# A change to a kernel

A Trainium2 kernel in raw Bass. Each change is traced through the code before it is run; then its result is given, and at the end why.

## The inputs

From the reference program:

~~~python
kernel_name = 'mk_macaron_d4_jaxref_r8_46a4c3'
~~~

The reference program's inputs, by name, type and shape:

~~~text
L0_attn_x: float32 [2, 1024, 128]
L0_attn_log_A: float32 [128]
L0_attn_B_w: float32 [128, 128]
L0_attn_B_b: float32 [128]
L0_attn_C_w: float32 [128, 128]
L0_attn_C_b: float32 [128]
L0_ffn_cn_w1: float32 [128, 128]
L0_ffn_cn_b1: float32 [128]
L0_ffn_cn_w2: float32 [128, 64]
L0_ffn_cn_b2: float32 [64]
L0_ffn_cn_w3: float32 [64, 32]
L0_ffn_cn_b3: float32 [32]
L0_ffn_cn_w4: float32 [32, 1]
L0_ffn_cn_b4: float32 [1]
L0_ffn_gc_w1: float32 [128, 64]
L0_ffn_gc_b1: float32 [64]
L0_ffn_gc_w2: float32 [64, 32]
L0_ffn_gc_b2: float32 [32]
L0_ffn_gc_w3: float32 [32, 1]
L0_ffn_gc_b3: float32 [1]
L0_ffn_adaptive_range: float32 [1]
L1_attn_Wq: float32 [128, 128]
L1_attn_bq: float32 [128]
L1_attn_Wk: float32 [128, 128]
L1_attn_bk: float32 [128]
L1_attn_Wv: float32 [128, 128]
L1_attn_bv: float32 [128]
L1_attn_Wo: float32 [128, 128]
L1_attn_bo: float32 [128]
L1_ffn_router_w: float32 [128, 8]
L1_ffn_up_w: float32 [7, 128, 512]
L1_ffn_gate_w: float32 [7, 128, 512]
L1_ffn_down_w: float32 [7, 512, 128]
L1_ffn_shared_up_w: float32 [128, 512]
L1_ffn_shared_gate_w: float32 [128, 512]
L1_ffn_shared_down_w: float32 [512, 128]
L2_attn_norm_w: float32 [128]
L2_attn_norm_b: float32 [128]
L2_attn_qkv_w: float32 [384, 128]
L2_attn_qkv_b: float32 [384]
L2_attn_proj_w: float32 [128, 128]
L2_attn_proj_b: float32 [128]
L2_ffn_w1_w: float32 [512, 128]
L2_ffn_w1_s: float32 [512]
L2_ffn_w2_w: float32 [512, 128]
L2_ffn_w2_s: float32 [512]
L2_ffn_h1_w: float32 [512, 512]
L2_ffn_h1_s: float32 [512]
L2_ffn_h2_w: float32 [512, 512]
L2_ffn_h2_s: float32 [512]
L2_ffn_w3_w: float32 [128, 512]
L2_ffn_w3_s: float32 [128]
L3_attn_norm1_w: float32 [128]
L3_attn_norm2_w: float32 [128]
L3_attn_g_wq: float32 [128, 128]
L3_attn_g_kv_down: float32 [128, 32]
L3_attn_g_k_up: float32 [32, 32]
L3_attn_g_v_up: float32 [32, 32]
L3_attn_g_wo: float32 [128, 128]
L3_attn_l_wq: float32 [128, 128]
L3_attn_l_wk: float32 [128, 32]
L3_attn_l_wv: float32 [128, 32]
L3_attn_l_wo: float32 [128, 128]
L3_ffn_Wg: float32 [128, 32]
L3_ffn_W1: float32 [32, 128, 64]
L3_ffn_W2: float32 [32, 64, 128]
L3_ffn_W3: float32 [32, 128, 64]
L3_ffn_Ws1: float32 [128, 128]
L3_ffn_Ws2: float32 [128, 128]
L3_ffn_Ws3: float32 [128, 128]
~~~

## The kernel

This version passes the check below. Parts that the changes do not touch are left out, as marked.

~~~python
from contextlib import ExitStack
import numpy as np
import concourse.bass as bass
from concourse import mybir
ALU = mybir.AluOpType
ACT = mybir.ActivationFunctionType
AX = mybir.AxisListType
F32 = mybir.dt.float32
BF16 = mybir.dt.bfloat16
U16 = mybir.dt.uint16
I32 = mybir.dt.int32
P = 128
D = 128
# ... lines 14 to 17 left out
NC = N // CH
TPC = CH // P
# ... lines 20 to 53 left out
    def chain(self, ins):
        self.after(self.did(ins))
class Core:
    def __init__(self, nc, ctx):
        self.nc, self.ctx = nc, ctx
# ... lines 59 to 71 left out
        self.psum = ctx.enter_context(nc.psum_tensor("psum", [P, 8, CH], F32))
    def sb(self, ctx, name, shape, dt=F32):
        return ctx.enter_context(self.nc.sbuf_tensor(name, shape, dt))
# ... lines 75 to 93 left out
class LayerNorm:
    BANKS = (6, 7)
    def __init__(self, core, ctx, tag, banks=BANKS, ahead=0, call=None):
# ... lines 97 to 109 left out
    def join(self, v, c):
        if self.call is None:
            return
        k = self.k
        v.wait_ge(k.routed_in[c], 16 * (self.call + 1))
        tiles = slice(TPC * c, TPC * (c + 1))
        v.tensor_tensor(k.x[:, tiles, :], k.x[:, tiles, :], k.routed[:, tiles, :], ALU.add).then_inc(self.joined, 1)
# ... lines 117 to 126 left out
    def normalise(self, v, c):
        k = self.k
        v.wait_ge(self.var_ready, TPC * (c + 1 - self.ahead))
        v.wait_ge(self.rstd_ready, c + 1 - self.ahead)
        for t in range(TPC * c, TPC * (c + 1)):
            v.tensor_scalar(k.xn[:, t, :], k.x[:, t, :], k.meanvar[:, t, 0:1], k.rstd[:, t:t + 1],
                            ALU.subtract, ALU.mult).then_inc(self.xn_ready, 1)
# ... lines 134 to 147 left out
    def tensor(self, pe, c):
        k = self.k
        if c >= 2:
            pe.wait_ge(self.xnT_ready, c - 1)
        for t in range(TPC):
            if c >= self.ahead:
                pe.wait_ge(self.xn_ready, TPC * (c - self.ahead) + t + 1)
            ins = pe.transpose(k.psum[:, self.banks[c % len(self.banks)], t * P:(t + 1) * P], k.xn[:, TPC * c + t, :], k.c("ident"))
        ins.then_inc(self.turned, 1)
# ... lines 157 to 160 left out
class Ahead:
    def __init__(self, core, ctx, tag, src, dst, behind=None, rms_eps=None, grow=None, eps=LN_EPS):
        self.k, self.src, self.dst, self.behind, self.rms_eps = core, src, dst, behind, rms_eps
        self.grow, self.eps = grow, eps
        if rms_eps:
            self.square = core.sb(ctx, tag + "square", [P, NT])
# ... lines 167 to 182 left out
    def normalise(self, v, c):
        k = self.k
        v.wait_ge(self.var_ready, TPC * (c + 1))
        v.wait_ge(self.rstd_ready, c + 1)
        for t in range(TPC * c, TPC * (c + 1)):
            if self.rms_eps:
                ins = v.tensor_scalar(self.dst[:, t, :], self.src[:, t, :], k.rstd[:, t:t + 1], None, ALU.mult)
            else:
                ins = v.tensor_scalar(self.dst[:, t, :], self.src[:, t, :], k.meanvar[:, t, 0:1], k.rstd[:, t:t + 1], ALU.subtract, ALU.mult)
            ins.then_inc(self.xn_ready, 1)
    def pool(self, g, c):
# ... lines 194 to 197 left out
        if self.rms_eps:
            mean = k.meanvar[:, a:b, 0]
            g.tensor_tensor(self.square[:, a:b], mean, mean, ALU.mult).then_inc(self.square_step, 1)
            g.wait_ge(self.square_step, 2 * c + 1)
            g.tensor_tensor(self.square[:, a:b], self.square[:, a:b], var, ALU.add).then_inc(self.square_step, 1)
# ... lines 203 to 210 left out
class FrontNorm:
    def __init__(self, core, ctx, tag, on_scalar=False, places=PLACES):
# ... lines 213 to 248 left out
    def vector(self, v, p):
# ... lines 250 to 252 left out
        for t in self.tiles(p):
            v.tensor_scalar(k.xn[:, t, :], k.x[:, t, :], k.meanvar[:, t, 0:1], k.rstd[:, t:t + 1],
                            ALU.subtract, ALU.mult).then_inc(self.xn_ready, 1)
    def scalar(self, act, p):
        k = self.k
        act.wait_ge(self.rstd_ready, p + 1)
        for t in self.tiles(p):
            act.activation(k.xn[:, t, :], k.x[:, t, :], ACT.Identity, bias=self.minus[:, t:t + 1],
                           scale=k.rstd[:, t:t + 1]).then_inc(self.xn_ready, 1)
    def turn(self, pe, p, bank):
        k = self.k
        for i, t in enumerate(self.tiles(p)):
            pe.wait_ge(self.xn_ready, TPC * p + i + 1)
            ins = pe.transpose(k.psum[:, bank, i * P:(i + 1) * P], k.xn[:, t, :], k.c("ident"))
        ins.then_inc(self.turned, 1)
# ... lines 268 to 299 left out
def front_stage(core, w0, w0_in, w0_rest, first, later, tag):
    nc = core.nc
    CYCLES = 3
    PAIRS = NC // 2
# ... lines 304 to 312 left out
    with ExitStack() as ctx:
# ... lines 314 to 394 left out
        def _(v):
# ... lines 396 to 399 left out
            def numbers():
                v.wait_ge(core.const_in, 16)
                s.chain(v.tensor_reduce(behind[:, :], core.c("earlier"), AX.X, ALU.add))
                v.tensor_scalar(core.xn_row[:, :, D], core.c("block_start")[:, 0:NT], behind[:, 0:1], float(P), ALU.subtract, ALU.add).then_inc(core.numbered, 1)
                v.tensor_scalar(core.spare[:, :], core.c("block_start"), behind[:, 0:1], float(N + 2 * P - 1), ALU.subtract, ALU.add).then_inc(core.numbered, 1)
# ... lines 405 to 417 left out
            def part_sum(call, p):
                v.wait_ge(norms[2 * call].xnT_ready, p + 1)
                v.tensor_reduce(ctx_sum[:, p:p + 1], out(p), AX.X, ALU.add).then_inc(sum_ready, 1)
# ... lines 421 to 439 left out
            def join(call, p):
                v.wait_ge(back, call * NC + p + 1)
                v.scalar_tensor_tensor(x_of(p), core.psum[:, TAIL_BANK[p], :], 0.5, x_of(p), ALU.mult, ALU.add).then_inc(joined, 1)
# ... lines 443 to 548 left out
        def _(pe):
# ... lines 550 to 561 left out
            def layer3(cyc, q):
                a, _ = L0_COLS["cn_w3"]
                pe.wait_ge(hid2_ready, cyc * PAIRS + q + 1)
# ... lines 565 to 567 left out
            def layer4(cyc, q):
                a, n = L0_COLS["cn_w4"]
                pe.wait_ge(hid3_ready, cyc * PAIRS + q + 1)
# ... lines 571 to 693 left out
        def _(act):
# ... lines 695 to 710 left out
            def gelu3(cyc, q):
                act.wait_ge(l3_out, cyc * PAIRS + q + 1)
                act.activation(hid3[:, q, :], core.psum[0:64, L3_BANK + q, :], ACT.Gelu, bias=w("cn_b3", 64)).then_inc(hid3_ready, 1)
            def tanh4(cyc, q):
                for p in (2 * q, 2 * q + 1):
                    act.wait_ge(l4_out, cyc * NC + p + 1)
                    act.activation(gate[:, p, :], core.psum[:, p, :], ACT.Tanh, bias=half_b[:, 0:1], scale=0.5).then_inc(gate_ready, 1)
# ... lines 718 to 757 left out
            act.activation(decay[:, :], w("log_A"), ACT.Tanh, scale=0.5).then_inc(decay_ready, 1)
# ... lines 759 to 785 left out
def top1_stage(core, ahead, w1, w1_in, dram_experts, shared, shared_in, sorted_x, routed_y, cleared, scattered, returned, call, tag, later=False, last_work=None):
    nc = core.nc
    E, HT = 8, 4
# ... lines 789 to 799 left out
    with ExitStack() as ctx:
        ln = LayerNorm(core, ctx, tag, ahead=ahead)
# ... lines 802 to 964 left out
            def turn(k):
                pe.wait_ge(rows_in[group_of[k]], 16)
                if k:
                    pe.wait_ge(rowsT_ready, k)
                pe.transpose(core.psum[:, TURN, 0:P], rows[:, k, 0:D], core.c("ident")).then_inc(turn_pe, 1)
# ... lines 970 to 1032 left out
        def _(v):
# ... lines 1034 to 1040 left out
            v.tensor_tensor(logit[:, :, :], lp, wide(most[:, :]), ALU.subtract).then_inc(shifted, 1)
# ... lines 1042 to 1125 left out
            def join(c):
                v.wait_ge(core.routed_in[c], 16 * (call + 1))
                tiles = slice(TPC * c, TPC * (c + 1))
                v.tensor_tensor(core.x[:, tiles, :], core.x[:, tiles, :], core.routed[:, tiles, :], ALU.add).then_inc(joined, 1)
# ... lines 1130 to 1141 left out
def mlp_stage(core, w2, w2_in, tag, ahead, norms, call=None):
# ... lines 1143 to 1145 left out
    PAIRS = ((0, 1), (3, 2))
# ... lines 1147 to 1158 left out
    with ExitStack() as ctx:
        ln = LayerNorm(core, ctx, tag, ahead=ahead, call=call)
# ... lines 1161 to 1175 left out
        summed = core.sem(ctx, tag + "summed")
# ... lines 1177 to 1204 left out
        def _(g):
# ... lines 1206 to 1208 left out
            for layer, name in enumerate(("h1T", "h2T")):
# ... lines 1210 to 1212 left out
                g.tensor_tensor(s3, a11, a21, ALU.subtract).then_inc(joint_ready, 1)
                g.wait_ge(joint_ready, 4 * layer + 1)
                g.tensor_tensor(s2, s1, a11, ALU.subtract).then_inc(joint_ready, 1)
                g.wait_ge(joint_ready, 4 * layer + 3)
                g.tensor_tensor(s4, a12, s2, ALU.subtract).then_inc(joint_ready, 1)
# ... lines 1218 to 1221 left out
        def _(act):
            act.wait_ge(w2_in, 16)
            ln.scalar(act, 0)
            for c in range(NC):
                for j in range(HT):
# ... lines 1227 to 1232 left out
                    act.activation(gate[:, n % 2, :], core.psum[:, GATE[n % 2], :], ACT.Silu, scale=w("s1", j)).then_inc(silu_ready, 1)
            def keep(u, p, which, read_by):
                for j in range(HALF):
                    act.wait_ge(product_pe, multiplied(u, p, j))
                    if u and read_by is not None:
                        act.wait_ge(summed, sum_of(u - 1, read_by, j))
                    dst = kept[:, which, j, :] if which < 2 else result(u, HALF + j, 1)
                    act.activation(dst, core.psum[:, BANK_A + j, :], ACT.Copy).then_inc(kept_ready, 1)
            def gelu(u, row, side, which=None):
                scale = ("sh1", "sh2")[u // 2]
                for j in range(HALF):
# ... lines 1244 to 1247 left out
                    else:
                        act.wait_ge(summed, sum_of(u, which, j))
                        src = dst
                    act.activation(dst, src, ACT.Gelu, scale=w(scale, HALF * row + j)).then_inc(gelu_ready, 1)
# ... lines 1252 to 1260 left out
        def _(pe):
# ... lines 1262 to 1293 left out
            for u in range(UNITS):
# ... lines 1295 to 1305 left out
                for j in range(HALF):
                    if u:
                        pe.wait_ge(summed, sum_of(u - 1, C11, j))
# ... lines 1309 to 1320 left out
                for j in range(HALF):
                    if u:
                        pe.wait_ge(summed, sum_of(u - 1, C21, j))
# ... lines 1324 to 1331 left out
                for j in range(HALF):
                    pe.wait_ge(summed, sum_of(u, C22, j))
# ... lines 1334 to 1338 left out
        def _(v):
# ... lines 1340 to 1349 left out
            def part(u, t, k):
                left, right = ((source(u, k, 1), source(u, k, 0)), (source(u, HALF + k, 1), apart[:, T1, k, :]),
                               (source(u, HALF + k, 1), source(u, k, 1)), (source(u, HALF + k, 0), apart[:, T2, k, :]))[t]
                if t in (T2, T4):
                    v.wait_ge(apart_ready, parted(u, T1 if t == T2 else T2, k))
                if u:
                    v.wait_ge(product_pe, multiplied(u - 1, (P5, P6, P7, P4)[t], 1))
                v.tensor_tensor(apart[:, t, k, :], left, right, ALU.subtract).then_inc(apart_ready, 1)
# ... lines 1358 to 1393 left out
            for u in range(UNITS):
                for j in range(HALF):
                    v.wait_ge(kept_ready, copied(u, 0, j))
                    v.wait_ge(product_pe, multiplied(u, P2, j))
                    v.tensor_tensor(result(u, j, 0), core.psum[:, BANK_B + j, :], kept[:, 0, j, :], ALU.add).then_inc(summed, 1)
# ... lines 1399 to 1402 left out
                for j in range(HALF):
                    v.wait_ge(kept_ready, copied(u, 2, j))
                    v.wait_ge(product_pe, multiplied(u, P7, j))
                    v.tensor_tensor(result(u, HALF + j, 1), core.psum[:, BANK_C + j, :], result(u, HALF + j, 1), ALU.add).then_inc(summed, 1)
# ... lines 1407 to 1416 left out
                for j in range(HALF):
                    v.wait_ge(kept_ready, copied(u, 1, j))
                    v.wait_ge(product_pe, multiplied(u, P4, j))
                    v.tensor_tensor(result(u, HALF + j, 0), core.psum[:, BANK_C + j, :], kept[:, 1, j, :], ALU.add).then_inc(summed, 1)
# ... lines 1421 to 1432 left out
class Norm:
    BANKS = (6, 7)
    def __init__(self, core, ctx, tag, src, dst, rms=False, eps=LN_EPS, ahead=0, grow=None):
        self.ahead, self.grow = ahead, grow
        self.k, self.src, self.dst, self.rms, self.eps = core, src, dst, rms, eps
        self.square = core.sb(ctx, tag + "square", [P, NT])
# ... lines 1439 to 1453 left out
    def normalise(self, v, c):
        k = self.k
        v.wait_ge(self.var_ready, TPC * (c + 1 - self.ahead))
        v.wait_ge(self.rstd_ready, c + 1 - self.ahead)
        for t in range(TPC * c, TPC * (c + 1)):
            if self.rms:
                ins = v.tensor_scalar(self.dst[:, t, :], self.src[:, t, :], k.rstd[:, t:t + 1], None, ALU.mult)
            else:
                ins = v.tensor_scalar(self.dst[:, t, :], self.src[:, t, :], k.meanvar[:, t, 0:1], k.rstd[:, t:t + 1],
                                      ALU.subtract, ALU.mult)
            ins.then_inc(self.xn_ready, 1)
# ... lines 1465 to 1470 left out
    def pool(self, g):
        k = self.k
        s = Steps(g, self.pool_step)
        for c in range(self.ahead, NC):
            a, b = TPC * c, TPC * (c + 1)
            g.wait_ge(self.var_ready, b - TPC * self.ahead)
            var, mean, r = k.meanvar[:, a:b, 1], k.meanvar[:, a:b, 0], k.rstd[:, a:b]
# ... lines 1478 to 1486 left out
    def tensor(self, pe, c):
        k = self.k
        if c >= 2:
            pe.wait_ge(self.xnT_ready, c - 1)
        for t in range(TPC):
            if c >= self.ahead:
                pe.wait_ge(self.xn_ready, TPC * (c - self.ahead) + t + 1)
            ins = pe.transpose(k.psum[:, self.BANKS[c % 2], t * P:(t + 1) * P], self.dst[:, TPC * c + t, :], k.c("ident"))
        ins.then_inc(self.turned, 1)
    def scalar(self, act, c, gain=1.0, bias=0.0):
        k = self.k
        act.wait_ge(self.turned, c + 1)
        act.activation(k.xnT[:, c * CH:(c + 1) * CH], k.psum[:, self.BANKS[c % 2], :], ACT.Identity, bias=bias, scale=gain).then_inc(self.xnT_ready, 1)
class Stacks:
    PARTS = 3
    GUARDS = slice(96, 96 + PARTS)
    def __init__(self, core, ctx, tag, sems, scratch, rows, key_shape, ring, ahead, pair=1):
# ... lines 1504 to 1539 left out
    def load(self, sp, n, pieces=range(5)):
# ... lines 1541 to 1544 left out
        for half in [i for i in pieces if i < HALVES]:
            q = self.scratch[0][b, half, g * HD:(g + 1) * HD, :, :].rearrange("d i t -> (d i) t")
            sp.dma_start(self.qs[0:rows, slot, half, :, :].rearrange("r h t -> r (h t)"),
                         q.unsqueeze(1).broadcast_to([parts * HD, parts, GROUP * CH])).then_inc(sem, 16)
# ... lines 1549 to 1555 left out
class LastSplit:
# ... lines 1557 to 1570 left out
    def vector(self, v, p):
        for i, step in enumerate(self.steps):
# ... lines 1573 to 1575 left out
            v.tensor_tensor(self.rest[i], self.stacks.last[i] if p == 1 else self.rest[i], self.parts[i][:, p - 1, step % 2, :],
                            ALU.subtract).then_inc(self.rest_ready[i], 1)
# ... lines 1578 to 1582 left out
class Split:
# ... lines 1584 to 1605 left out
    def vector_part(self, v, step, p, i, source):
# ... lines 1607 to 1611 left out
        v.tensor_tensor(self.rest[i][:, :], source if p == 1 else self.rest[i][:, :], self.parts[i][:, p - 1, step % 2, :],
                        ALU.subtract).then_inc(self.rest_ready[i], 1)
# ... lines 1614 to 1626 left out
class BankSplit:
# ... lines 1628 to 1639 left out
    def part(self, act, step, p, i):
        if p == 0:
            act.wait_ge(self.heads_pe[i], step + 1)
            if step >= 2:
                act.wait_ge(self.spilled[i][step % 2], 16 * (self.PARTS, self.pair)[i] * (step // 2))
        else:
            act.wait_ge(self.rest_pe[i], (self.PARTS - 1) * step + p)
        act.activation(self.parts[i][:, p, step % 2, :], self.banks[i][step % 2], ACT.Copy).then_inc(self.part_ready[i], 1)
    def subtract(self, pe, step, p, i):
        n = self.banks[i][step % 2].shape[0]
        pe.wait_ge(self.part_ready[i], self.PARTS * step + p)
        pe.matmul(self.banks[i][step % 2], self.minus[0:n, 0:n], self.parts[i][:, p - 1, step % 2, :], start=False, stop=True,
                  skip_group_check=True).then_inc(self.rest_pe[i], 1)
# ... lines 1653 to 1664 left out
HEADS, HD = 16, 8
GROUP = 4
# ... lines 1667 to 1685 left out
def rope_project_stage(core, w3, w3_in, rope, v_all, stacks, tag):
# ... lines 1687 to 1694 left out
    with ExitStack() as ctx:
        ln = LayerNorm(core, ctx, tag, banks=(NORM_BANK, V_BANK, NORM_BANK, NORM_BANK))
# ... lines 1697 to 1721 left out
        def _(pe):
# ... lines 1723 to 1739 left out
            pe.wait_ge(rope.wide_ready, 2 * GROUP)
# ... lines 1741 to 1781 left out
            def turn(c, n):
                i, turned = ORDER[n]
                v.wait_ge(qk_pe, 4 * c + n + 1)
                if c:
                    v.wait_ge(sp_.heads_pe[i], c)
                at = c * CH % T
                column = qk_bank(i, turned)
                v.scalar_tensor_tensor((cosed, sined)[turned][:, i, :], core.psum[:, qk_bank(i, turned), :], rope.bias[:, column:column + 1],
                                       rope.table[:, turned, at:at + CH], ALU.add, ALU.mult).then_inc(qk_read, 1)
# ... lines 1791 to 1847 left out
def attend_guarded_stage(core, late_load, masks, masks_in, v_all, stacks, ones, w_out, w_out_in, b_out, out, tag, norms):
# ... lines 1849 to 1855 left out
    PROBS = 4
# ... lines 1857 to 1910 left out
    with ExitStack() as ctx:
# ... lines 1912 to 1981 left out
        def _(g):
# ... lines 1983 to 1991 left out
            def split(n, half, item):
# ... lines 1993 to 1996 left out
                part = left[:, half, :]
                for p in range(PARTS):
                    g.tensor_copy(most_parts[:, half, p, :], part).then_inc(split_step, 1)
                    if p < PARTS - 1:
                        g.wait_ge(split_step, done + 2 * p + 1)
                        g.tensor_tensor(rest[:, p, :], part, most_parts[:, half, p, :], ALU.subtract).then_inc(split_step, 1)
                        g.wait_ge(split_step, done + 2 * p + 2)
                        part = rest[:, p, :]
            def mask_probs(n, b):
                g.wait_ge(probs_ready, n * UNITS + first_unit[b + 1])
                part = probs[:, (n * BLOCKS + b) % PROBS, :, 0:P]
                g.affine_select(part, part, pattern=[[0, G], [1, P]], compare_op=ALU.is_ge, fill=0.0, base=0, channel_multiplier=-1).then_inc(masked, 1)
# ... lines 2009 to 2027 left out
        def _(pe):
# ... lines 2029 to 2035 left out
            def max_unit(i, n, unit):
                qt, lo, hi, h0, heads = unit
# ... lines 2038 to 2060 left out
            def scores(n, u):
                b, h0, heads = units[u]
# ... lines 2063 to 2096 left out
            def turn(n, half):
                pe.wait_ge(o_copied, 2 * n + half + 1)
                for t in range(KPH):
                    ins = pe.transpose(core.psum[:, O_BANK[half], t * P:(t + 1) * P], o[:, half, t * P:(t + 1) * P], core.c("ident"))
                ins.then_inc(o_turned, 1)
# ... lines 2102 to 2105 left out
            def project(c, bank):
                pe.wait_ge(oT_ready, c + 1)
                for t in range(TPC):
                    ins = pe.matmul(core.psum[:, bank, t * P:(t + 1) * P], core.xnT[:, c * CH + t * P:c * CH + (t + 1) * P], w_out, start=True, stop=True)
                ins.then_inc(y_pe, 1)
# ... lines 2111 to 2140 left out
        def _(act):
            def exps(n, u):
                b, h0, heads = units[u]
# ... lines 2144 to 2149 left out
                act.activation(probs[:, (n * BLOCKS + b) % PROBS, h0:h0 + heads, 0:wide], src, ACT.Exp, scale=SCALE).then_inc(probs_ready, 1)
# ... lines 2151 to 2179 left out
        def _(v):
            def max_unit(i, n, unit):
                qt, lo, hi, h0, heads = unit
# ... lines 2183 to 2186 left out
                v.tensor_reduce(most[:, row, h0:h0 + heads, qt % KPH], src, AX.X, ALU.max).then_inc(max_read, 1)
# ... lines 2188 to 2200 left out
            def normalise(n, half):
                v.wait_ge(o_turned, 2 * n + half + 1)
                turned = core.psum[:, O_BANK[half], :].rearrange("p (t h f) -> p t h f", h=G, f=32)
                if n or half:
                    v.wait_ge(o_ready, 2 * n + half)
                v.reciprocal(sums[:, :, :], turned[:, :, :, HD]).then_inc(sums_ready, 1)
                v.wait_ge(sums_ready, 2 * n + half + 1)
                t0, a = n // GPB * KT + half * KPH, n % GPB * (G * HD)
                dst = otok[:, t0:t0 + KPH, a:a + G * HD].rearrange("p t (h d) -> p t h d", d=HD)
                v.tensor_tensor(dst, turned[:, :, :, 0:HD], sums[:, :, :].unsqueeze(3).broadcast_to([P, KPH, G, HD]), ALU.mult).then_inc(o_ready, 1)
# ... lines 2211 to 2243 left out
def attend_causal_stage(core, masks, masks_in, v_all, stacks, w_out, w_out_in, out, tag, norms):
# ... lines 2245 to 2250 left out
    PROBS = 4
# ... lines 2252 to 2271 left out
    with ExitStack() as ctx:
# ... lines 2273 to 2330 left out
        def _(pe):
            pe.wait_ge(w_out_in, 16)
            def scores(n, u):
                b, h0, heads = units[u]
# ... lines 2335 to 2368 left out
            def turn(n, half):
                pe.wait_ge(o_copied, 2 * n + half + 1)
                for t in range(KPH):
                    ins = pe.transpose(core.psum[:, O_BANK[half], t * P:(t + 1) * P], o[:, half, t * P:(t + 1) * P], core.c("ident"))
                ins.then_inc(o_turned, 1)
# ... lines 2374 to 2377 left out
            def project(c, bank):
                pe.wait_ge(oT_ready, c + 1)
                for t in range(TPC):
                    ins = pe.matmul(core.psum[:, bank, t * P:(t + 1) * P], core.xnT[:, c * CH + t * P:c * CH + (t + 1) * P], w_out, start=True, stop=True)
                ins.then_inc(y_pe, 1)
# ... lines 2383 to 2408 left out
        def _(act):
            def exps(n, u):
                b, h0, heads = units[u]
# ... lines 2412 to 2423 left out
                act.activation(probs[:, (n * BLOCKS + b) % PROBS, h0:h0 + heads, 0:wide], src, ACT.Exp, scale=SCALE).then_inc(probs_ready, 1)
# ... lines 2425 to 2439 left out
        def _(v):
# ... lines 2441 to 2445 left out
            def mask_probs(n, b):
                v.wait_ge(probs_ready, n * UNITS + first_unit[b + 1])
                part = probs[:, (n * BLOCKS + b) % PROBS, :, 0:P]
                v.tensor_tensor(part, part, keep[:, :].unsqueeze(1).broadcast_to([P, G, P]), ALU.mult).then_inc(masked, 1)
            def normalise(n, half):
                v.wait_ge(o_turned, 2 * n + half + 1)
                turned = core.psum[:, O_BANK[half], :].rearrange("p (t h f) -> p t h f", h=G, f=32)
                if n or half:
                    v.wait_ge(o_ready, 2 * n + half)
                v.reciprocal(sums[:, :, :], turned[:, :, :, HD]).then_inc(sums_ready, 1)
                v.wait_ge(sums_ready, 2 * n + half + 1)
                t0, a = n // GPB * KT + half * KPH, n % GPB * (G * HD)
                dst = otok[:, t0:t0 + KPH, a:a + G * HD].rearrange("p t (h d) -> p t h d", d=HD)
                v.tensor_tensor(dst, turned[:, :, :, 0:HD], sums[:, :, :].unsqueeze(3).broadcast_to([P, KPH, G, HD]), ALU.mult).then_inc(o_ready, 1)
# ... lines 2460 to 2469 left out
            for n in range(GROUPS):
                for b in range(BLOCKS):
# ... lines 2472 to 2488 left out
                    if (n, b - KPH) in NORM_AHEAD:
                        following.normalise(v, NORM_AHEAD[n, b - KPH])
            copy_o(GROUPS - 1, 1)
            normalise(GROUPS - 1, 1)
            v.wait_ge(y_added, NC - 1)
            following.statistics(v, NC - 2)
            following.normalise(v, NC - 2)
            add(NC - 1, O_BANK[0])
def attend_band_stage(core, masks, masks_in, v_all, stacks, window, w_out, w_out_in, out, also, tag):
# ... lines 2498 to 2500 left out
    G = GROUP
# ... lines 2502 to 2510 left out
    PROBS = 3
# ... lines 2512 to 2515 left out
    with ExitStack() as ctx:
# ... lines 2517 to 2539 left out
        tail = LastSplit(core, ctx, tag + "t_", stacks, [core.sb(ctx, f"{tag}rest{i}", [part.shape[0], CH])[:, :] for i, part in enumerate(stacks.parts)])
# ... lines 2541 to 2568 left out
        def _(pe):
# ... lines 2570 to 2611 left out
            def turn(n, half):
                pe.wait_ge(o_copied, 2 * n + half + 1)
                for t in range(KPH):
                    ins = pe.transpose(core.psum[:, O_BANK + half, t * P:(t + 1) * P], o[:, half, t * P:(t + 1) * P], core.c("ident"))
                ins.then_inc(o_turned, 1)
# ... lines 2617 to 2620 left out
            def project(c, bank):
                pe.wait_ge(oT_ready, c + 1)
                for t in range(TPC):
                    ins = pe.matmul(core.psum[:, bank, t * P:(t + 1) * P], core.xnT[:, c * CH + t * P:c * CH + (t + 1) * P], w_out, start=True, stop=True)
                ins.then_inc(y_pe, 1)
            for step in range(STEPS):
# ... lines 2627 to 2638 left out
                if step - 2 in PROJECT:
# ... lines 2640 to 2644 left out
                    project(c, Y_BANK)
# ... lines 2646 to 2652 left out
            project(NC - 2, Y_BANK)
            pe.wait_ge(o_ready, 2 * GROUPS)
            project_turn(NC - 1, 0)
            project(NC - 1, 1)
        @block.scalar
        def _(act):
# ... lines 2659 to 2667 left out
            for step in range(STEPS):
# ... lines 2669 to 2673 left out
                act.activation(probs[:, step % PROBS, :, :, :].rearrange("p i h q -> p i (h q)"), src, ACT.Exp, scale=SCALE).then_inc(probs_ready, 1)
# ... lines 2675 to 2686 left out
        def _(v):
            def normalise(n, half):
                v.wait_ge(o_turned, 2 * n + half + 1)
                turned = core.psum[:, O_BANK + half, :].rearrange("p (t h f) -> p t h f", h=G, f=32)
                if n or half:
                    v.wait_ge(o_ready, 2 * n + half)
                v.reciprocal(sums[:, :, :], turned[:, :, :, HD]).then_inc(sums_ready, 1)
                v.wait_ge(sums_ready, 2 * n + half + 1)
                t0, a = n // GPB * KT + half * KPH, n % GPB * (G * HD)
                dst = otok[:, t0:t0 + KPH, a:a + G * HD].rearrange("p t (h d) -> p t h d", d=HD)
                v.tensor_tensor(dst, turned[:, :, :, 0:HD], sums[:, :, :].unsqueeze(3).broadcast_to([P, KPH, G, HD]), ALU.mult).then_inc(o_ready, 1)
# ... lines 2698 to 2711 left out
            for step in range(STEPS):
                n, u = divmod(step, UNITS)
                v.wait_ge(probs_ready, step + 1)
                part = probs[:, step % PROBS, :, :, :].rearrange("p i h q -> p (i h) q")
                v.tensor_tensor(part, part, keep[:, :].unsqueeze(1).broadcast_to([P, PER_UNIT * G, REACH]), ALU.mult).then_inc(masked, 1)
# ... lines 2717 to 2719 left out
                if u == 0 and n:
                    normalise(n - 1, 0)
                if u == 2 and n:
                    normalise(n - 1, 1)
                if step - 3 in PROJECT:
                    add(PROJECT[step - 3], Y_BANK)
            normalise(GROUPS - 1, 0)
            normalise(GROUPS - 1, 1)
            add(NC - 2, Y_BANK)
            add(NC - 1, 1)
def channels_stage(core, w4, w4_in, xr, tag, norms):
# ... lines 2731 to 2737 left out
    with ExitStack() as ctx:
        last = LayerNorm(core, ctx, tag + "x_", ahead=NC - 1)
        ln = Norm(core, ctx, tag, core.xn, xr, ahead=NC - 1)
# ... lines 2741 to 2814 left out
        def _(act):
# ... lines 2816 to 2820 left out
            for b in range(NB):
                act.wait_ge(most_ready, b + 1)
                act.activation(prob[:, b, :], core.psum[:, S_BANK[b], 0:D], ACT.Exp, bias=most[:, b:b + 1], scale=SCALE,
# ... lines 2824 to 2828 left out
        def _(v):
# ... lines 2830 to 2832 left out
            for t in range(NT):
                if t == TPC:
                    last.normalise(v, NC - 1)
                    v.wait_ge(last.xn_ready, TPC)
                    ln.statistics(v, NC - 1)
                if t == 2 * TPC:
                    ln.normalise(v, NC - 1)
                v.wait_ge(qk_pe, t + 1)
                v.tensor_tensor(qk[:, t, :, :].rearrange("p i d -> p (i d)"), core.psum[:, t % 2, 0:2 * D], w("qk_b"), ALU.add).then_inc(qk_ready, 1)
            for b in range(NB):
                v.wait_ge(score_pe, b + 1)
                s.chain(v.tensor_reduce(most[:, b:b + 1], core.psum[:, S_BANK[b], 0:D], AX.X, ALU.max))
                v.tensor_scalar(most[:, b:b + 1], most[:, b:b + 1], -SCALE, None, ALU.mult).then_inc(most_ready, 1)
            for b in range(NB):
                v.wait_ge(exps, b + 1)
                s.chain(v.reciprocal(total[:, b:b + 1], total[:, b:b + 1]))
                v.tensor_scalar(prob[:, b, :], prob[:, b, :], total[:, b:b + 1], None, ALU.mult).then_inc(prob_ready, 1)
            for c in range(NC):
# ... lines 2851 to 2854 left out
                for norm in following:
# ... lines 2856 to 2858 left out
                    if c == 1:
                        norm.normalise(v, 0)
def top4_stage(core, ahead, w5, w5_in, dram_experts, dram_factor, tag, norm=None, last_work=None, dram_out=None):
    nc = core.nc
    E, TOP, CAPACITY = 32, 4, 4 * N * 4 // 32
    PAIRS = E // 2
    HALF = P // 2
    STEPS = NC + PAIRS * NC
# ... lines 2867 to 2878 left out
    def pair_of(n):
        return n // NC - 1 if n < BY_CHUNK else PAIRS - 2 + (n - BY_CHUNK) % 2
# ... lines 2881 to 2885 left out
    with ExitStack() as ctx:
        ln = LayerNorm(core, ctx, tag, banks=(0, 1), ahead=ahead)
# ... lines 2888 to 2899 left out
        before = core.sb(ctx, tag + "before", [P, P])
# ... lines 2901 to 2962 left out
        def _(sp):
# ... lines 2964 to 2973 left out
            sp.dma_start(shared[:, :, :], dram_experts[PAIRS]).then_inc(shared_in, 16)
# ... lines 2975 to 2983 left out
            for pair in range(PAIRS):
                if pair + FACTORS < PAIRS:
                    factors(pair + FACTORS)
                if pair + SLOTS < PAIRS:
# ... lines 2988 to 3036 left out
            def turn():
                pe.wait_ge(factor_ready, 1)
                pe.wait_ge(ranks_read, 1)
                for c in range(NC):
                    ins = pe.transpose(core.psum[:, TURNED, c * P:(c + 1) * P], factor[:, TPC * c:TPC * (c + 1), :].rearrange("p t e -> p (t e)"), core.c("ident"))
                ins.then_inc(turn_pe, 1)
# ... lines 3043 to 3106 left out
        def _(v):
            s = Steps(v, dve_step)
            v.tensor_tensor(before[:, :], core.c("earlier"), core.c("ones"), ALU.subtract).then_inc(before_set, 1)
# ... lines 3110 to 3119 left out
            v.tensor_tensor(logit[:, :, :], lp, wide(top[:, :, 0]), ALU.subtract).then_inc(shifted, 1)
# ... lines 3121 to 3123 left out
            s.chain(v.tensor_reduce(places[:, :], above[:, :, :], AX.X, ALU.add))
# ... lines 3125 to 3131 left out
            s.chain(v.tensor_reduce(total[:, :], prob[:, :, :], AX.X, ALU.add))
            s.chain(v.reciprocal(total[:, :], total[:, :]))
# ... lines 3134 to 3174 left out
            for n in range(BY_CHUNK, STEPS):
# ... lines 3176 to 3182 left out
                if c >= 0 and odd and following:
                    following.normalise(v, c)
# ... lines 3185 to 3189 left out
class TurnTable:
    TILES, KV = T // P, 4
    QK = D + KV * HD
    HN = QK // HD
    def __init__(self, core, ctx, tag, w5, kind):
        self.src = w5[:, L3_COLS[kind + "cos"][0]:L3_COLS[kind + "cos"][0] + 2 * self.TILES * HD]
        self.turn_by = core.sb(ctx, tag + "turn_by", [P, 2, self.TILES, HD * GROUP])
        self.table = core.sb(ctx, tag + "table", [P, self.TILES, 2, self.QK])
    def scalar(self, act, wide_made, nth):
        wide, n = self.turn_by, 2 * self.TILES * HD
        by_tile = self.src.unsqueeze(2).broadcast_to([P, n, GROUP])
        act.activation(wide[:, :, :, :].rearrange("p f k (d h) -> p (f k d) h", h=GROUP), by_tile, ACT.Copy).then_inc(wide_made, 1)
        act.wait_ge(wide_made, nth)
        for f in range(2):
            dst = self.table[:, :, f, :].rearrange("p k (g r) -> p k g r", r=HD * GROUP)
            act.activation(dst, wide[:, f, :, :].unsqueeze(2).broadcast_to([P, self.TILES, self.HN // GROUP, HD * GROUP]), ACT.Copy)
def gqa_project_stage(core, w5, w5_in, table, v_all, stacks, xr, kind, tag):
    nc = core.nc
    EPS = RMS_EPS
    KV = 4
    QK = D + KV * HD
# ... lines 3211 to 3215 left out
    with ExitStack() as ctx:
# ... lines 3217 to 3220 left out
            row_made = core.sem(ctx, tag + "row_made")
        else:
            ln = Norm(core, ctx, tag, core.xn, xr, rms=True, eps=RMS_EPS, ahead=NC - 1)
        PAIR = stacks.pair
        TILES = T // P
        HN = QK // HD
        WIDE = 2 * QK + VW
        sp_ = BankSplit(core, ctx, tag, [[core.psum[0:n, bank, :] for bank in banks] for n, banks in ((D, (4, 6)), (PAIR * VW, (5, 7)))], stacks)
# ... lines 3229 to 3235 stand in the diff
        early = core.sb(ctx, tag + "early", [P, 1])
        qkv_pe = core.sem(ctx, tag + "qkv_pe")
        v_ready = core.sem(ctx, tag + "v_ready")
        turned_by = core.sem(ctx, tag + "turned_by")
        dve_step = core.sem(ctx, tag + "dve_step")
        mean_ready = core.sem(ctx, tag + "mean_ready")
        root_ready = core.sem(ctx, tag + "root_ready")
        summed = core.sem(ctx, tag + "summed")
        squared = core.sem(ctx, tag + "squared")
# ... lines 3245 to 3256 left out
        QKV_BANK, Q_BANK, K_BANK = (0, 1, 2, 3), (4, 6), (5, 7)
        DOWN_BANK, UP_BANK = 4, 5
        PAIRS = TPC // 2
        @block.gpsimd
        def _(g):
            sp_.pool(g)
            ln.pool(g)
            if kind == "g":
# ... lines 3265 to 3268 left out
                for t in range(NT):
                    g.tensor_scalar(core.xn[:, t, :], core.x[:, t, :], core.meanvar[:, t, 0:1], rise[:, t:t + 1], ALU.subtract, ALU.mult).then_inc(row_made, 1)
# ... lines 3271 to 3274 left out
        def _(pe):
            pe.wait_ge(w5_in, 16)
            if kind == "g":
                pe.transpose(core.psum[0:LATENT, DOWN_BANK, 0:P], w("g_down"), core.c("ident")).then_inc(down_pe, 1)
                ln.tensor(pe, 0)
                pe.wait_ge(down_ready, 1)
                a = L3_COLS["g_k"][0]
                pe.matmul(core.psum[:, UP_BANK, 0:3 * VW], down_turned[:, :], w5[0:LATENT, a:a + 3 * VW], start=True, stop=True).then_inc(up_pe, 1)
            def project_tile(t):
                pe.wait_ge(ln.xnT_ready, t // TPC + 1)
# ... lines 3285 to 3290 stand in the diff
                    project_tile(t)
            def turn(c):
                pe.wait_ge(heads_ready, c + 1)
                if c == 0:
                    pe.wait_ge(sp_.minus_ready, 1)
                if c == 1:
                    pe.wait_ge(ln.xnT_ready, NC)
                if c >= 2:
                    sp_.read(pe, c - 2, 0)
                for t in range(TPC):
                    ins = pe.matmul(core.psum[:, Q_BANK[c % 2], t * P:(t + 1) * P], heads[:, c, t, 0:D], core.c("ident"),
                                    start=(t == 0), stop=True, skip_group_check=True)
                ins.then_inc(sp_.heads_pe[0], 1)
                step, odd = divmod(c, PAIR)
                rows = slice(odd * VW, (odd + 1) * VW)
                for t in range(TPC):
                    ins = pe.matmul(core.psum[rows, K_BANK[step % 2], t * P:(t + 1) * P], heads[:, c, t, D:QK], core.c("ident"),
                                    start=(t == 0), stop=True, tile_position=(0, odd * VW), skip_group_check=True)
                if odd == PAIR - 1:
                    ins.then_inc(sp_.heads_pe[1], 1)
            def subtract(c, p):
                sp_.subtract(pe, c, p, 0)
                step, odd = divmod(c, PAIR)
                if odd == PAIR - 1:
                    sp_.subtract(pe, step, p, 1)
            if kind == "l":
                ln.tensor(pe, 0)
            ln.tensor(pe, 1)
            if kind == "g":
                pe.wait_ge(joined_ready, 4)
# ... lines 3321 to 3339 stand in the diff
            act.wait_ge(w5_in, 16)
            gain = w("norm1" if kind == "g" else "norm2")
            def values(k):
                t = 2 * k
                act.wait_ge(turned_by, k + 1)
                bank = QKV_BANK[t % TPC]
                act.activation(v_all[:, t:t + 2, :], core.psum[:, bank:bank + 2, 2 * QK:WIDE], ACT.Copy).then_inc(v_ready, 1)
            def part(c, p):
                sp_.part(act, c, p, 0)
# ... lines 3349 to 3365 stand in the diff
                act.activation(down_turned[:, :], core.psum[0:LATENT, DOWN_BANK, 0:P], ACT.Copy).then_inc(down_ready, 1)
                act.activation(joined[:, 0:D], w("g_q"), ACT.Copy).then_inc(joined_ready, 1)
                ln.scalar(act, 0, gain=gain)
                act.activation(joined[:, QK:QK + D], w("g_qr"), ACT.Copy).then_inc(joined_ready, 1)
                act.wait_ge(up_pe, 1)
                act.activation(joined[:, D:QK], core.psum[:, UP_BANK, 0:VW], ACT.Copy).then_inc(joined_ready, 1)
                act.activation(joined[:, QK + D:WIDE], core.psum[:, UP_BANK, VW:3 * VW], ACT.Copy).then_inc(joined_ready, 1)
# ... lines 3373 to 3401 stand in the diff
            s = Steps(v, dve_step)
            for c in range(ln.ahead, NC):
                ln.statistics(v, c)
            for c in range(ln.ahead, NC - 1):
                ln.normalise(v, c)
            def products(c, k):
                t = TPC * c + 2 * k
                v.wait_ge(qkv_pe, t + 2)
                if c:
                    v.wait_ge(summed, c)
                bank = QKV_BANK[2 * k]
                at = t % TILES
                v.tensor_tensor(both[:, 2 * k:2 * k + 2, :, :].rearrange("p t f q -> p t (f q)"), core.psum[:, bank:bank + 2, 0:2 * QK],
                                table[:, at:at + 2, :, :].rearrange("p t f q -> p t (f q)"), ALU.mult).then_inc(turned_by, 1)
            def per_head(a):
                return a.rearrange("p t (g h) -> p (t g) h", h=GROUP)
            def both_products(c):
                for k in range(PAIRS):
                    products(c, k)
            def join(c):
# ... lines 3422 to 3455 stand in the diff
        core.sem(ctx, "last")
        block = core.block(ctx)
        @block.sync
        def _(sp):
            for _, _, sem in loads:
                sp.wait_ge(sem, 16)
def build(nc, dram, dram_out):
    with ExitStack() as ctx:
        core = Core(nc, ctx)
# ... lines 3465 to 3478 left out
        scratch = [nc.dram_tensor("scratch_q", (NB, HALVES, GPB * HD, Split.PARTS, GROUP * CH), BF16, kind="Internal").ap(),
# ... lines 3480 to 3482 left out
        def part(tile, cols):
            def of(name, rows=P):
                a, n = cols[name]
                return tile[0:rows, a:a + n]
            return of
        w3_, w5_ = part(w3, L1_COLS), part(w5, L3_COLS)
# ... lines 3489 to 3492 left out
        core.routed_in = [core.weight_sem(ctx, f"routed_in{c}") for c in range(NC)]
        core.x_in = [core.weight_sem(ctx, f"x_in{c}") for c in range(NC)]
        core.ident_in = core.weight_sem(ctx, "ident_in")
        core.const_in = core.weight_sem(ctx, "const_in")
        w0_rest = core.weight_sem(ctx, "w0_rest")
        shared_in = core.weight_sem(ctx, "shared_in")
        core.doubled = core.weight_sem(ctx, "doubled")
        core.zero_set = core.weight_sem(ctx, "zero_set")
        core.mhalf_set = core.weight_sem(ctx, "mhalf_set")
        core.numbered = core.weight_sem(ctx, "numbered")
        def only(tag):
            return lambda ctx: [Ahead(core, ctx, tag, core.x, core.xn)]
        with ExitStack() as mctx:
# ... lines 3506 to 3510 left out
            with ExitStack() as actx:
                v_all = core.sb(actx, "a1_v_all", [P, NT, D])
                stacks = Stacks(core, actx, "a1_", sems["a1_"], scratch, (P, P), [GROUP, T], 3, 1)
# ... lines 3514 to 3558 left out
def laid_out(i):
# ... lines 3560 to 3562 left out
    for dst, src, sign in ((0, 2, 1), (1, 3, -1), (2, 0, -1), (3, 1, 1)):
# ... lines 3564 to 3580 left out
        both = np.concatenate([w, shared[None]])
# ... lines 3582 to 3599 left out
    def grouped(w):
        return w.reshape(w.shape[0], -1, GROUP, HD).swapaxes(2, 3).reshape(w.shape)
# ... lines 3602 to 3652 left out
~~~

## The check

Each version is built for the chip and then run in the instruction-level simulator with its race detector on. The run must end, and the outputs must be finite and agree with the reference within bounds. A version can fail by a data race, a semaphore race, a deadlock, NaN or inf, wrong values, a read of memory that it has not written, or a refusal by the build. The simulator fills memory that was never written with NaN and refuses most reads of bytes that still belong to an earlier tile.

## Change 1, to the kernel above

~~~diff
--- before.py
+++ after.py
@@ -3229,7 +3229,7 @@
         stacks.last = [sp_.banks[0][(NC - 1) % 2], sp_.banks[1][(NC // PAIR - 1) % 2]]
         both = core.sb(ctx, tag + "both", [P, TPC, 2, QK])
         heads = core.sb(ctx, tag + "heads", [P, NC, TPC, QK])
-        square = core.sb(ctx, tag + "squares", [P, TPC, HN, HD])
+        square = core.sb(ctx, tag + "squares", [P, TPC, QK])
         mean = core.sb(ctx, tag + "mean", [P, TPC, HN])
         root = core.sb(ctx, tag + "root", [P, TPC, HN])
         slope = core.sb(ctx, tag + "slope", [P, TPC, HN])
@@ -3285,6 +3285,7 @@
                 if t >= TPC:
                     pe.wait_ge(turned_by, (t - TPC) // 2 + 1)
                     pe.wait_ge(v_ready, (t - TPC) // 2 + 1)
+                    pe.wait_ge(squared, (t - TPC) // 2 + 1)
                 pe.matmul(core.psum[:, QKV_BANK[t % TPC], 0:WIDE], core.xnT[:, t * P:(t + 1) * P], weights, start=True, stop=True).then_inc(qkv_pe, 1)
             def project(c):
                 for t in range(TPC * c, TPC * (c + 1)):
@@ -3321,19 +3322,13 @@
             project(0)
             ln.tensor(pe, 2)
             project(1)
+            turn(0)
             ln.tensor(pe, 3)
-            project(2)
-            project_tile(3 * TPC)
-            turn(0)
-            project_tile(3 * TPC + 1)
-            subtract(0, 1)
-            project_tile(3 * TPC + 2)
-            subtract(0, 2)
-            project_tile(3 * TPC + 3)
-            turn(1)
-            for c in range(1, NC - 1):
+            for c in range(NC - 1):
                 subtract(c, 1)
                 subtract(c, 2)
+                if c + 2 < NC:
+                    project(c + 2)
                 turn(c + 1)
         @block.scalar
         def _(act):
@@ -3349,17 +3344,19 @@
                 step, odd = divmod(c, PAIR)
                 if odd == PAIR - 1:
                     sp_.part(act, step, p, 1)
-            def squares(c):
-                act.wait_ge(summed, c + 1)
+            def squares(c, k):
+                t = TPC * c + 2 * k
+                act.wait_ge(qkv_pe, t + 2)
                 if c:
                     act.wait_ge(mean_ready, c)
-                dst = square[:, :, :, :].rearrange("p t (g h) d -> p (t g) d h", h=GROUP)
-                act.activation(dst, heads[:, c, :, :].rearrange("p t (g d h) -> p (t g) d h", d=HD, h=GROUP), ACT.Square).then_inc(squared, 1)
+                bank = QKV_BANK[2 * k]
+                act.activation(square[:, 2 * k:2 * k + 2, :], core.psum[:, bank:bank + 2, 0:QK], ACT.Square).then_inc(squared, 1)
             def roots(c):
                 act.wait_ge(mean_ready, c + 1)
                 act.activation(root[:, :, :], mean[:, :, :], ACT.Abs_reciprocal_sqrt).then_inc(root_ready, 1)
-            def all_values(c):
+            def squares_and_values(c):
                 for k in range(PAIRS):
+                    squares(c, k)
                     values(PAIRS * c + k)
             if kind == "g":
                 act.wait_ge(down_pe, 1)
@@ -3373,29 +3370,19 @@
             if kind == "l":
                 ln.scalar(act, 0, gain=gain)
             ln.scalar(act, 1, gain=gain)
+            squares_and_values(0)
             ln.scalar(act, 2, gain=gain)
-            all_values(0)
-            squares(0)
-            all_values(1)
+            roots(0)
+            squares_and_values(1)
+            part(0, 0)
             ln.scalar(act, 3, gain=gain)
-            roots(0)
-            squares(1)
-            all_values(2)
-            roots(1)
-            part(0, 0)
-            squares(2)
-            roots(2)
-            part(0, 1)
-            part(0, 2)
-            part(1, 0)
-            part(1, 1)
-            part(1, 2)
-            all_values(3)
-            squares(3)
-            part(2, 0)
-            roots(3)
-            part(2, 1)
-            part(2, 2)
+            for c in range(1, NC):
+                roots(c)
+                part(c - 1, 1)
+                part(c - 1, 2)
+                if c + 1 < NC:
+                    squares_and_values(c + 1)
+                    part(c, 0)
             act.activation(early[:, :], core.zero[:, 0:1], ACT.Exp)
         @block.vector
         def _(v):
@@ -3422,34 +3409,24 @@
                 v.wait_ge(turned_by, PAIRS * (c + 1))
                 v.tensor_tensor(heads[:, c, :, :], both[:, :, 0, :], both[:, :, 1, :], ALU.add).then_inc(summed, 1)
             def means(c):
-                v.wait_ge(squared, c + 1)
-                s.chain(v.tensor_reduce(mean[:, :, :], square[:, :, :, :], AX.X, ALU.add))
+                v.wait_ge(squared, PAIRS * (c + 1))
+                by_head = square[:, :, :].rearrange("p t (g d h) -> p (t g) h d", d=HD, h=GROUP)
+                s.chain(v.tensor_reduce(mean[:, :, :].rearrange("p t (g h) -> p (t g) h", h=GROUP), by_head, AX.X, ALU.add))
                 v.tensor_scalar(mean[:, :, :], mean[:, :, :], 1.0 / HD, EPS, ALU.mult, ALU.add).then_inc(mean_ready, 1)
             def scale(c):
                 v.wait_ge(root_ready, c + 1)
-                s.chain(v.reciprocal(root[:, :, :], root[:, :, :]))
                 s.chain(v.scalar_tensor_tensor(slope[:, :, :], root[:, :, :], -0.5, root[:, :, :], ALU.mult, ALU.mult))
                 s.chain(v.tensor_tensor(slope[:, :, :], slope[:, :, :], mean[:, :, :], ALU.mult))
                 s.chain(v.scalar_tensor_tensor(root[:, :, :], slope[:, :, :], 1.5, root[:, :, :], ALU.add, ALU.mult))
                 h4 = heads[:, c, :, :].rearrange("p t (g d h) -> p (t g) d h", d=HD, h=GROUP)
                 v.tensor_tensor(h4, h4, per_head(root[:, :, :]).unsqueeze(2).broadcast_to([P, TPC * HN // GROUP, HD, GROUP]), ALU.mult).then_inc(heads_ready, 1)
-            both_products(0)
-            join(0)
-            ln.normalise(v, NC - 1)
-            both_products(1)
-            means(0)
-            join(1)
-            both_products(2)
-            scale(0)
-            means(1)
-            join(2)
-            scale(1)
-            means(2)
-            scale(2)
-            both_products(3)
-            join(3)
-            means(3)
-            scale(3)
+            for c in range(NC):
+                both_products(c)
+                means(c)
+                join(c)
+                scale(c)
+                if c == 0:
+                    ln.normalise(v, NC - 1)
 def last_stage(core, loads):
     nc = core.nc
     with ExitStack() as ctx:
~~~

### Trace

1. The hunks, in order.
 - `square` goes from `[P, TPC, HN, HD]` to `[P, TPC, QK]`. The size is equal, since HN = QK // HD.
 - `project_tile` gains a wait on `squared`.
 - The PE order becomes project(1), turn(0), ln.tensor(3), then a loop of subtract, project(c+2), turn(c+1).
 - ACT `squares(c, k)` now reads PSUM banks 2k and 2k+1, columns 0:QK, after `qkv_pe`. `all_values` becomes `squares_and_values`.
 - The ACT order becomes a loop.
 - On DVE, `means` waits for PAIRS*(c+1) and reduces a permuted view, `scale` loses one reciprocal, and the order becomes a loop.

2. Sizes. PAIRS = TPC//2 = 2, NC = 4, TPC = 4, QK = 128 + 32 = 160, HN = 20. `square` was 4*20*8 = 640 fp32 per partition and is 4*160 = 640 now. Space does not move. A row of 3*160 plus values stays in one 512-column bank as before.

3. Does the new PE wait hang? Tile t=4 wants `turned_by`, `v_ready` and `squared` at 1. Tile 6 wants 2, tile 8 wants 3, tile 15 wants (11)//2+1 = 6. `squared` rises by two per chunk, so 6 comes with chunk 2. ACT runs squares_and_values(0) before anything that needs project(1), so tiles 4 to 7 are released.

4. The three queues in the first trips.
 - DVE: both_products(0) needs qkv_pe 4 (project(0)). means(0) needs squared 2. ACT meets it with waits qkv_pe 2, turned_by 1, qkv_pe 4, turned_by 2. join(0) follows, then scale(0) needs root_ready 1.
 - ACT reaches roots(0) after ln.scalar(2), which needs `turned` 3 from ln.tensor(pe, 2), issued right after project(0). That closes.
 - PE turn(0) needs heads_ready 1 from scale(0). ln.tensor(3) needs xn_ready from `ln.normalise(v, NC - 1)`, which DVE issues after scale(0). ACT part(0,0) needs heads_pe 1, and ln.scalar(3) then needs turned 4. No cycle.

5. Middle and last trips.
 - Middle: ACT roots(1) needs mean_ready 2, which needs squared 4, already issued. part(0,1) needs rest_pe 1 from subtract(0,1), and subtract(0,2) needs part(0,1). project(2) then needs turned_by 3 and 4, v_ready 3 and 4, squared 3 and 4, all from chunk 1. turn(1) needs heads_ready 2 and xnT_ready 4. ACT squares(2,0) needs qkv_pe 10 and mean_ready 2.
 - Last: ACT roots(3), part(2,1), part(2,2), against PE subtract(2,1), subtract(2,2), turn(3). turn(3) needs heads_ready 4, from scale(3) after roots(3). It drains. D is closed on the printed lines.

6. Banks of the transposes. ln.tensor(2) and (3) use banks 6 and 7. turn(0) writes 4 and 5. turn(1) writes 6 and waits `xnT_ready, NC`, so ln.scalar has read 6 and 7. Project banks are 0 to 3. Closed.

7. Is the arithmetic kept? The square is now taken of the unrotated 0:QK columns, while heads = cos part + sin part. A rotation within a head keeps the sum over d, so `by_head` (g d h to h d) gives the same mean per head, in g-then-h order as `per_head` has it. Removing `v.reciprocal` leaves root = 1/sqrt(mean) from `Abs_reciprocal_sqrt`. The step y(1.5 - 0.5 m y²) is the Newton step for exactly that value. The old reciprocal before this step is odd for a passing kernel, since it would make y = sqrt(m). By the function's name the new form is the consistent one, though how the simulator evaluates the function is not shown. That leaves a residual risk of F.

8. Reuse of `square`: squares(1,0) waits mean_ready 1, whose tensor_scalar comes after the chained reduce. Reuse of `mean`: scale(0) waited root_ready 1, so roots(0) has read it. Reuse of `root`: roots(1) waits mean_ready 2, issued on DVE after scale(0)'s last read. The earlier order rested on the same later-increment relation.

9. `heads` inside DVE: join(c) writes it, and scale(c)'s last op reads it. Formerly `squared` followed a wait on `summed`, which gave a semaphore path from join to scale. That path is gone, because `squares` no longer waits `summed`. Now three chained DVE instructions stand between, each waited through `dve_step`. An in-order engine whose later instruction has completed has completed the earlier one. The Trainium skill (VectorE page) also reports that one intervening op removes the stale read. Probably ordered; a lesser risk.

10. Who reads banks 0 to 3, and when? DVE `products(c, k)` does `v.wait_ge(qkv_pe, t + 2)` and reads `core.psum[:, bank:bank + 2, 0:2 * QK]` with bank = QKV_BANK[2k]. ACT `squares(c, k)` does `act.wait_ge(qkv_pe, t + 2)` and reads `core.psum[:, bank:bank + 2, 0:QK]` of the same banks. For c=0, k=0 both are released by qkv_pe reaching 2, on banks 0 and 1, all 128 partitions. Does any semaphore order them? ACT's other wait is `mean_ready` c, which concerns the earlier chunk. DVE's other wait is `summed` c. Neither waits for the other on this pair.

11. Is two reads a conflict? The PSUM page of the Trainium skill says that ScalarE and VectorE on the same bank and quadrant at once raise the collision error, reads against reads included, and colliding readers mostly get wrong data. `values` in the same code carries `act.wait_ge(turned_by, k + 1)` before reading those banks, although its columns 2*QK:WIDE need nothing from DVE. Its only use on that edge is to keep ACT off the bank until DVE has read it. The old `squares` read `heads` in SBUF and so never met this. The new one sits in front of `values`, without that wait.

12. Can the schedule hide it? For c=0, ACT has finished ln.scalar(1) and DVE its normalise calls, and both then stand at qkv_pe 2. For k=1 ACT waits turned_by 1 inside values(0) before squares(0,1), and DVE goes to products(0,1) at the same point. In every chunk the pair is unordered, and overlap is likely.

13. Weighing. No deadlock, no space fault, no unwritten read. The first fault met is the unordered ACT and DVE access to banks 0 and 1 in chunk 0, a bank conflict under the stated rule. What remains open is whether the detector counts two reads, besides the value question of step 7. The forecast is a race on a PSUM bank.

Verdict before the run: it fails with a data race (chance of passing: 39 in 100).

### Result

The version failed with a data race.

~~~text
PsumBankConflict: PSUM bank conflict (core 0): Activation READ(psum) and the earlier DVE READ(psum) both use PSUM bank 0, partitions 0-31, and nothing orders them: the earlier instruction is DVE instruction #1640 and engine Activation is only synchronized with DVE instructions through #1619.
Prior Instruction I-18704 : DVE TensorTensor wait:S[gp_qkv_pe]>=2 out=[dt.float32@gp_both_set:[[1280, 128], [1, 640]]] in=[dt.float32@psum_set:[[4096, 128], [512, 2], [1, 320]], dt.float32@gp_table_set:[[2560, 128], [1, 640]]] op=AluOpType.mult  update:S[gp_turned_by]++1
Current Instruction I-18596 : ACT Activation wait:S[gp_qkv_pe]>=2 out=[dt.float32@gp_squares_set:[[640, 128], [1, 320]]] in=[dt.float32@psum_set:[[4096, 128], [512, 2], [1, 160]], 0, 1, 0] func=ActivationFunctionType.Square  update:S[gp_squared]++1
~~~

## Trying a fix

Steps 10 and 11 found it. Activation I-18596 is `squares(0, 0)`, I-18704 is DVE `products(0, 0)`, and both wait only for `gp_qkv_pe` at 2 before reading bank 0. The repair supplies a wait on `turned_by`, counted `PAIRS * c + k + 1`, ahead of the Square.

~~~diff
--- before.py
+++ after.py
@@ -3348,4 +3348,5 @@
                 t = TPC * c + 2 * k
                 act.wait_ge(qkv_pe, t + 2)
+                act.wait_ge(turned_by, PAIRS * c + k + 1)
                 if c:
                     act.wait_ge(mean_ready, c)
~~~

The Square now starts after the DVE product on its two banks, the edge that `values` uses with the same count. The product waits for `qkv_pe` and `summed` only, never for that Square, so no cycle closes; the later DVE read of those banks follows a `project_tile` that waits for `squared`. Left over are the removed reciprocal of step 7 and the weaker `heads` ordering of step 9, which the first fault may have hidden. Chance of passing: 79 in 100.

The patched version passed the check.

The pass confirms that the missing order on the pairs of banks was the only fault that the check found; the patched version was not run on a chip. The patch cures it and keeps the PSUM squares. It gives up the overlap of each Square with the product on its own two banks. The kept `qkv_pe` wait is now redundant, since `products` makes the same wait before it raises `turned_by`.

## Why change 1 failed

The rule that decides comes from the message, and the PSUM page of the Trainium skill states it too: two engines that access one bank and quadrant at once collide, reads against reads included. The kernel before the change squared `heads` in SBUF, so it had no such read.

A chip could be harmed: the same page measures an error status and mostly wrong data for overlapping readers (this kernel not run on one).

The trace in hindsight. The forecast was right, and steps 10 and 11 decided it. Step 2 is false where it says "A row of 3*160 plus values": `WIDE = 2 * QK + VW`, so it is 2*160 = 320 columns plus the values; the conclusion about the bank was not harmed.

Step 12's picture of both engines standing at `qkv_pe` 2 is a guess about timing; the missing order does not need it. The result settles step 13's doubt: the checker counts two reads.

The patched version keeps the removal of the `reciprocal` and passed, so the values of step 7 are within the check's bounds without it. Why the earlier kernel passed with it stays open. The join-to-scale order of step 9 also stands in the patched version as the change left it, and the detector accepted it.

To carry over. When a ScalarE or VectorE read is moved from SBUF to a PSUM bank, list every access, read or write, that another engine makes to that bank in the same 32-partition quadrants, and check that a semaphore orders each against the new read; a shared wait on the producing matmul orders neither against the other.
